# A change to a kernel

A Trainium2 kernel in raw Bass. Each change is traced through the code before it is run; then its result is given, and at the end why.

## The inputs

The reference program's inputs, by name, type and shape:

~~~text
r_dense: float32 [512, 128]
ids: int32 [512, 26]
tbl_0: float32 [1250, 128]
tbl_1: float32 [12500, 128]
tbl_2: float32 [125000, 128]
tbl_3: float32 [1000, 128]
tbl_4: float32 [1250, 128]
tbl_5: float32 [12500, 128]
tbl_6: float32 [1250, 128]
tbl_7: float32 [12500, 128]
tbl_8: float32 [1000, 128]
tbl_9: float32 [1000, 128]
tbl_10: float32 [12500, 128]
tbl_11: float32 [1000, 128]
tbl_12: float32 [12500, 128]
tbl_13: float32 [1000, 128]
tbl_14: float32 [1250, 128]
tbl_15: float32 [1250, 128]
tbl_16: float32 [1250, 128]
tbl_17: float32 [12500, 128]
tbl_18: float32 [1000, 128]
tbl_19: float32 [1250, 128]
tbl_20: float32 [12500, 128]
tbl_21: float32 [1250, 128]
tbl_22: float32 [1250, 128]
tbl_23: float32 [1250, 128]
tbl_24: float32 [12500, 128]
tbl_25: float32 [1250, 128]
W_top1: float32 [479, 512]
b_top1: float32 [512]
W_top2: float32 [512, 256]
b_top2: float32 [256]
W_top3: float32 [256, 1]
~~~

## The kernel

This version passes the check below. Parts that the changes do not touch are left out, as marked.

~~~python
import numpy as np
import concourse.bass as bass
from concourse import mybir
from contextlib import ExitStack
P = 128
B = 512
D = 128
TILES = B // P
ROWS = [1250, 12500, 125000, 1000, 1250, 12500, 1250, 12500, 1000, 1000, 12500, 1000, 12500,
        1000, 1250, 1250, 1250, 12500, 1000, 1250, 12500, 1250, 1250, 1250, 12500, 1250]
TABLES = len(ROWS)
FEATURES = TABLES + 1
HIDDEN1, HIDDEN2 = 512, 256
N1 = HIDDEN1 // P
SELECT_PARTS = 125
SELECTED_COUNT = 13
SELECTED = sorted((f for f in range(TABLES) if ROWS[f] <= 1250), key=lambda f: ROWS[f])[:SELECTED_COUNT]
GATHERED = [f for f in range(TABLES) if f not in SELECTED]
PLACES = [ROWS[f] // SELECT_PARTS for f in SELECTED]
MAX_PLACES = max(PLACES)
CHUNK0 = [sum(PLACES[:k]) for k in range(SELECTED_COUNT + 1)]
ROW0_AT = {n: at for at, n in enumerate(sorted(set(PLACES)))}
GROUP = 4
GROUPS = -(-len(GATHERED) // GROUP)
SLOTS = 32
SLOT_FEATURE = [f + 1 for f in GATHERED] + [f + 1 for f in SELECTED] + [0]
DENSE_SLOT = FEATURES - 1
SELECT_SLOT0 = len(GATHERED)
MOVING = FEATURES - 1
FOUR = P // SLOTS
BATCH = 8
BATCHES = P // (BATCH * FOUR)
TWO = 2
PAIR_COLUMNS = TWO * MOVING
GRAM_BANKS = 4
assert BATCH * PAIR_COLUMNS <= 512
HALF = SLOTS // 2
WIDE = MOVING - HALF + 1
NARROW = HALF - 1
TAIL_COLUMNS = HALF - WIDE
BIAS_AT = WIDE * SLOTS
PACKED = 3 * P
assert BIAS_AT < PACKED and TAIL_COLUMNS * (TAIL_COLUMNS + 1) // 2 <= HALF
def packed_at(j):
    if j >= HALF:
        return SLOTS * (j - HALF)
    if j > TAIL_COLUMNS:
        w = HALF - j
        return SLOTS * w + HALF + w
    return HALF + j * (j - 1) // 2
PAIR_CHUNKS = PACKED // P
DENSE_CHUNK = PAIR_CHUNKS
CHUNKS1 = PAIR_CHUNKS + 1
WARM_UP_PRODUCTS = 3, 2
ONEHOTS = 12
IDS_BUFFERS = 3
SPREAD_FIRST = 3
PART_BUFFERS = 3
AHEAD = 2
RAW_BUFFERS = 3
WEIGHT_LOADS = 3
W1_HALVES = 1, 0
WEIGHT_COLS = CHUNKS1 * HIDDEN1 // 2
LOADS = SELECTED_COUNT + WEIGHT_LOADS
EARLY = 2 * P
LATE_PARTS = 2
ROWS_BEHIND = 2
DIRECT = 2
PAIR_TILES = 2
LAST = TILES - 1
PAIRS = TILES // PAIR_TILES
SAMPLES = PAIR_TILES * P
BANKS1 = 2
BLOCKS = N1 // BANKS1
N2 = HIDDEN2 // P
assert BLOCKS * SAMPLES == 512 and N2 == 2
def raw_landed_at(n):
    return sum(32 if m < SELECTED_COUNT else 16 for m in range(n % RAW_BUFFERS, n + 1, RAW_BUFFERS))
def behind_pe(gather):
    return min(12 * gather // 5 - 12, CHUNK0[-1])
def late_places(part):
    return range(PLACES[-1] * part // LATE_PARTS, PLACES[-1] * (part + 1) // LATE_PARTS)
def schedule():
    order = [("keep_warm", WARM_UP_PRODUCTS[0])] + [("spread_ids", k) for k in range(SPREAD_FIRST)]
    order.append(("keep_warm", WARM_UP_PRODUCTS[1]))
    for k in range(SELECTED_COUNT):
        if k == 4:
            order.append(("dense_high", 0))
        order += [("select", k), ("rows", 1 if k >= ROWS_BEHIND else 0)]
    P0, P1, P2, P3 = ([("products", BATCHES * t + n) for n in range(BATCHES)] for t in range(TILES))
    row = ("rows", 1)
    order += [
        ("weights_in", 0), ("dense_low", 0),
        ("select_late", 0), P0[0], row, ("weights_in", 1),
        ("select_late", 1), P0[1], row,
        P0[2], P0[3], ("pack", 0), P1[0], row,
        P1[1], ("pack_act", 0), ("weights_in", 2), P1[2],
        P1[3], ("pack", 1), ("pairsT", 0), row,
        P2[0], ("pack_act", 1), P2[1], ("dense", 0), ("pairsT", 1),
        P2[2], ("layer1", 0), row,
        P2[3], ("pack", 2),
        P3[0], ("pack_act", 2), P3[1], ("dense", 1), ("pairsT", 2),
        P3[2], P3[3], ("pack", 3), ("pack_act", 3), ("layer2", 0),
        ("pairsT", 3), ("scores", 0), ("layer1", 1), ("layer2", 1), ("scores", 1),
    ]
    group = 0
    for step, n in order:
        if step == "rows":
            for group in range(group, group + n):
                yield step, group
            group += n > 0
        else:
            yield step, n
SCHEDULE = list(schedule())
assert [n for step, n in SCHEDULE if step == "rows"] == list(range(GROUPS * TILES))
def build(nc, idx, ids_by_table, dense_t, tables, w1, w2, b2, w3, out):
    fp32, fp32r, i32 = mybir.dt.float32, mybir.dt.float32r, mybir.dt.int32
    ALU, ACT = mybir.AluOpType, mybir.ActivationFunctionType
    with ExitStack() as ctx:
        def sb(name, shape, dt=fp32):
            return ctx.enter_context(nc.sbuf_tensor(name, shape, dt))
        def sem(name):
            return ctx.enter_context(nc.semaphore(name))
        idx_sb = sb("idx_sb", [P, TILES, TABLES], i32)
        ids_rel = sb("ids_rel", [P, IDS_BUFFERS, B])
        minus_row0 = sb("minus_row0", [P, len(ROW0_AT)])
# ... lines 127 to 129 left out
        table_h = sb("table_h", [P, PART_BUFFERS, MAX_PLACES, D], fp32r)
        table_l = sb("table_l", [P, PART_BUFFERS, MAX_PLACES, D], fp32r)
        onehot = sb("onehot", [P, ONEHOTS, B], fp32r)
# ... lines 133 to 139 left out
        ids_16_stored = nc.dram_tensor("ids_16_stored", (SELECTED_COUNT, B), mybir.dt.int16).ap()
        ids_all = sb("ids_all", [P, IDS_BUFFERS, B], mybir.dt.int16)
        ids_rows = sb("ids_rows", [SELECTED_COUNT, B], i32)
        ids_rows_r = sb("ids_rows_r", [P, B], fp32r)
        ones_at = sb("ones_at", [P, SELECTED_COUNT], fp32r)
# ... lines 145 to 150 left out
        w2_h, w2_l = (onehot[:, at:at + N1 // 2, :].rearrange("p c (u n) -> p (c u) n", n=HIDDEN2)
                      for at in (0, N1 // 2))
        h1T_h, h1T_l = (onehot[:, at:at + N1 // 2, :].rearrange("p c (u n) -> p (c u) n", n=SAMPLES)
                        for at in (N1, N1 + N1 // 2))
        b2_w3 = sb("b2_w3", [P, 2, N2])
        h2T = sb("h2T", [P, N2, SAMPLES])
        y_row = sb("y_row", [1, B])
        sums = ctx.enter_context(nc.psum_tensor("sums", [P, 2, 512], fp32))
        rowsT = ctx.enter_context(nc.psum_tensor("rowsT", [P, GROUP, P], fp32))
        mlpT = ctx.enter_context(nc.psum_tensor("mlpT", [P, 512], fp32))
        gram = ctx.enter_context(nc.psum_tensor("gram", [P, GRAM_BANKS, 512], fp32))
        idx_landed = sem("idx_landed")
        ids_rows_landed = sem("ids_rows_landed")
# ... lines 164 to 169 left out
        ids_spread = sem("ids_spread")
# ... lines 171 to 178 left out
        row0_ready = sem("row0_ready")
        ids_rel_done = sem("ids_rel_done")
# ... lines 181 to 183 left out
        load_low = sem("load_low")
        dense_copied = sem("dense_copied")
        dense_high = sem("dense_high")
        dense_low = sem("dense_low")
        onehot_built = sem("onehot_built")
        chunk_selected = sem("chunk_selected")
        late_selected = sem("late_selected")
        late_copied = sem("late_copied")
        selected_copied = sem("selected_copied")
        rows_turned = sem("rows_turned")
        rows_copied = sem("rows_copied")
        products_done = sem("products_done")
        low_quadrants_copied = sem("low_quadrants_copied")
        high_quadrants_copied = sem("high_quadrants_copied")
# ... lines 198 to 209 left out
        h2_by_dve = sem("h2_by_dve")
        y_summed = sem("y_summed")
        y_done = sem("y_done")
        stored = [sem(f"stored{t}") for t in range(PAIRS)]
        def slot_view(slot, samples=slice(0, B)):
            return featT[:, samples.start // P:samples.stop // P, :, :, slot].rearrange("p t g b -> p t b g")
        def by_sample(x):
            return x.rearrange("p (t b g) -> p t b g", b=FOUR, g=P // FOUR)
        def group_slots(m):
            return range(GROUP * (m % GROUPS), min(GROUP * (m % GROUPS) + GROUP, len(GATHERED)))
        def high_low(n):
            if n < SELECTED_COUNT:
                first = DIRECT if n == 0 else 0
                return [x[0:SELECT_PARTS, n % PART_BUFFERS, first:PLACES[n], :].rearrange("p r d -> p (r d)")
                        for x in (table_h, table_l)] + [SELECT_PARTS, first * D, PLACES[n] * D]
            n -= SELECTED_COUNT
            if n < 2:
                half = slice(W1_HALVES[n] * CHUNKS1 // 2, (W1_HALVES[n] + 1) * CHUNKS1 // 2)
                return [x[:, half, :].rearrange("p c n -> p (c n)") for x in (w1_h, w1_l)] + [P, 0, WEIGHT_COLS]
            return [x.rearrange("p c n -> p (c n)") for x in (w2_h, w2_l)] + [P, 0, N1 * HIDDEN2]
        def pairsT(t):
            bank = mlpT[:, 0:PACKED] if t < LAST else gram[:, 0, 0:PACKED]
            return bank.rearrange("p (c b) -> p c b", b=P)
        def pairs_of(x, t):
            return x[:, :, P * (t % PAIR_TILES):P * (t % PAIR_TILES + 1)]
        def hidden1(g):
            return [x[:, BLOCKS * g:BLOCKS * (g + 1), :].rearrange("p c b -> p (c b)") for x in (h1T_h, h1T_l)]
        def hidden2(o):
            return (rowsT[:, 0:SAMPLES // P, :].rearrange("p f b -> p (f b)"), mlpT[:, 0:SAMPLES])[o]
        score = rowsT[0:1, 0:SAMPLES // P, :].rearrange("p f b -> p (f b)")
        def table_parts(n, first=0, end=MAX_PLACES):
            cols = slice(first * D, min(end, PLACES[n]) * D)
            src = tables[SELECTED[n]].rearrange("(p r) d -> p (r d)", r=PLACES[n])
            return [(raw[lo:hi, n % RAW_BUFFERS, cols], src[lo:hi, cols]) for lo, hi in ((0, 112), (112, SELECT_PARTS))]
        block = ctx.enter_context(nc.Block())
        @block.sync
        def _(sp):
            sp.dma_start(ids_rows[:], ids_by_table).then_inc(ids_rows_landed, 16)
            for n in range(LOADS):
                buf = n % RAW_BUFFERS
                if n == AHEAD:
                    sp.wait_ge(ids_16_ready, 1)
                    sp.dma_start(ids_16_stored, ids_16[:]).then_inc(ids_16_out, 16)
                if SPREAD_FIRST <= n < SELECTED_COUNT:
                    if n == SPREAD_FIRST:
                        sp.wait_ge(ids_16_out, 16)
                    if n >= SPREAD_FIRST + IDS_BUFFERS:
                        sp.wait_ge(ids_rel_done, n - IDS_BUFFERS + 1)
                    sp.dma_start(ids_all[:, n % IDS_BUFFERS, :], ids_16_stored[n:n + 1, :].broadcast_to([P, B])
                                 ).then_inc(ids_landed[n % IDS_BUFFERS], 16)
                if n == 0:
                    for dst, src in table_parts(0, end=DIRECT):
                        sp.dma_start(dst, src).then_inc(first_places_landed, 16)
                    for dst, src in table_parts(0, first=DIRECT):
                        sp.dma_start(dst, src).then_inc(raw_landed[0], 16)
                    continue
                if n >= RAW_BUFFERS:
                    sp.wait_ge(load_low, n - RAW_BUFFERS + 1)
                if n == RAW_BUFFERS:
                    sp.wait_ge(chunk_selected, DIRECT)
                if n < SELECTED_COUNT:
                    for dst, src in table_parts(n):
                        sp.dma_start(dst, src).then_inc(raw_landed[buf], 16)
                elif n < SELECTED_COUNT + 2:
                    half = W1_HALVES[n - SELECTED_COUNT]
                    sp.dma_start(raw[:, buf, 0:WEIGHT_COLS], w1[:, WEIGHT_COLS * half:WEIGHT_COLS * (half + 1)]
                                 ).then_inc(raw_landed[buf], 16)
                else:
                    sp.dma_start(raw[:, buf, 0:N1 * HIDDEN2], w2).then_inc(raw_landed[buf], 16)
                if n == 3:
                    sp.dma_start(denseT[:], dense_t).then_inc(dense_landed, 16)
            for at, x in enumerate((b2, w3)):
                sp.dma_start(b2_w3[:, at, :], x.rearrange("o (c p) -> p (o c)", p=P), allow_slow_non_contiguous=True
                             ).then_inc(b2_w3_landed, 16)
            out_by_pair = out.rearrange("(t b) o -> t o b", b=SAMPLES)
            for n in range(PAIRS):
                sp.wait_ge(y_done, n + 1)
                sp.dma_start(out_by_pair[n], y_row[:, SAMPLES * n:SAMPLES * (n + 1)]).then_inc(stored[n], 16)
            for n in range(PAIRS):
                sp.wait_ge(stored[n], 16)
        @block.gpsimd
        def _(pool):
            nc.gpsimd.iota(partition[:], pattern=[[1, 1]], base=0, channel_multiplier=1,
                           allow_small_or_imprecise_dtypes=True).then_inc(partition_ready, 1)
            nc.gpsimd.memset(identity[:], 0.0).then_inc(identity_zeroed, 1)
            pool.wait_ge(identity_zeroed, 1)
            nc.gpsimd.affine_select(out=identity[:], in_=identity[:], compare_op=ALU.not_equal, fill=1.0, base=0,
                                    pattern=[[-1, P]], channel_multiplier=1).then_inc(identity_ready, 1)
            pool.wait_ge(idx_landed, 16)
            for t in range(TILES):
                for s, f in enumerate(GATHERED):
                    if t >= 1:
                        pool.wait_ge(rows_landed[s], 16 * t)
                    if t >= 2:
                        pool.wait_ge(rows_turned, GROUPS * (t - 2) + s // GROUP + 1)
                    chunks = behind_pe(len(GATHERED) * t + s)
                    if chunks > 0:
                        pool.wait_ge(chunk_selected, chunks)
                    pool.indirect_dma_start(
                        rows[:, t % 2, s, :], None, tables[f],
                        bass.IndirectOffsetOnAxis(ap=idx_sb[:, t, f:f + 1], axis=0)).then_inc(rows_landed[s], 16)
        def copy_batch(copy, n, quadrants):
            t, batch = divmod(n, BATCHES)
            for b in quadrants:
                rows_of_b = slice(SLOTS * b, SLOTS * (b + 1))
                blocks = gram[rows_of_b, n % GRAM_BANKS, 0:BATCH * PAIR_COLUMNS].rearrange(
                    "p (g k) -> p g k", k=PAIR_COLUMNS)
                src = blocks[:, :, MOVING * (b % TWO):MOVING * (b % TWO + 1)].rearrange("p g j -> p j g")
                last = copy(products[rows_of_b, t % 2, :, BATCH * batch:BATCH * (batch + 1)], src)
            return last
        def pack_narrow(copy, t, columns):
            for j in columns:
                last = copy(packed[:, t % 2, packed_at(j):packed_at(j) + j], narrow[:, j - 1, 0:j])
            return last
        @block.scalar
        def _(act):
            def load_in(n):
                high, _, parts, first, cols = high_low(n)
                act.wait_ge(raw_landed[n % RAW_BUFFERS], raw_landed_at(n))
                if PART_BUFFERS <= n < SELECTED_COUNT:
                    act.wait_ge(chunk_selected, CHUNK0[n - PART_BUFFERS + 1])
                elif n == LOADS - 1:
                    act.wait_ge(late_selected, PLACES[-1])
                nc.scalar.copy(high, raw[0:parts, n % RAW_BUFFERS, first:cols]).then_inc(load_high, 1)
            def ids_in(k):
                buf, at = k % IDS_BUFFERS, ROW0_AT[PLACES[k]]
                if k < SPREAD_FIRST:
                    act.wait_ge(ids_spread, k + 1)
                    ids = gram[0:SELECT_PARTS, k, :]
                else:
                    act.wait_ge(ids_landed[buf], 16 * len(range(SPREAD_FIRST + (k - SPREAD_FIRST) % IDS_BUFFERS, k + 1,
                                                                IDS_BUFFERS)))
                    ids = ids_all[0:SELECT_PARTS, buf, :]
                if k >= IDS_BUFFERS:
                    act.wait_ge(onehot_built, CHUNK0[k - IDS_BUFFERS + 1])
                nc.scalar.activation(ids_rel[0:SELECT_PARTS, buf, :], ids, ACT.Identity,
                                     bias=minus_row0[0:SELECT_PARTS, at:at + 1]).then_inc(ids_rel_done, 1)
            act.dma_start(idx_sb[:], idx.rearrange("p (t f) -> p t f", t=TILES)).then_inc(idx_landed, 16)
            act.wait_ge(partition_ready, 1)
            for places, at in ROW0_AT.items():
                nc.scalar.activation(minus_row0[:, at:at + 1], partition[:], ACT.Identity,
                                     scale=-float(places)).then_inc(row0_ready, 1)
            act.wait_ge(row0_ready, len(ROW0_AT))
            for k in range(AHEAD):
                ids_in(k)
                load_in(k)
            for step, n in SCHEDULE:
                if step == "select":
                    if n + AHEAD < SELECTED_COUNT:
                        ids_in(n + AHEAD)
                        load_in(n + AHEAD)
                    act.wait_ge(chunk_selected, CHUNK0[n + 1])
                    samples = slice(0, B if n < SELECTED_COUNT - 1 else EARLY)
                    nc.scalar.copy(slot_view(SELECT_SLOT0 + n, samples), by_sample(sums[:, n % 2, samples])
                                   ).then_inc(selected_copied, 1)
                elif step == "select_late" and n == LATE_PARTS - 1:
                    act.wait_ge(late_selected, PLACES[-1])
                    nc.scalar.copy(slot_view(SELECT_SLOT0 + SELECTED_COUNT - 1, slice(EARLY, B)),
                                   by_sample(sums[:, SELECTED_COUNT % 2, EARLY:B])).then_inc(late_copied, 1)
                elif step == "dense_high":
                    act.wait_ge(dense_landed, 16)
                    nc.scalar.copy(dense_h[:], denseT[:]).then_inc(dense_high, 1)
                    nc.scalar.copy(slot_view(DENSE_SLOT), by_sample(denseT[:])).then_inc(dense_copied, 1)
                elif step == "weights_in":
                    load_in(SELECTED_COUNT + n)
                elif step == "rows":
                    slots = group_slots(n)
                    act.wait_ge(rows_turned, n + 1)
                    dst = featT[:, n // GROUPS, :, :, slots[0]:slots[-1] + 1]
                    nc.scalar.copy(dst.rearrange("p g b f -> p f b g"),
                                   rowsT[:, 0:len(slots), :].rearrange("p f (b g) -> p f b g", b=FOUR)
                                   ).then_inc(rows_copied, 1)
                elif step == "products":
                    act.wait_ge(products_done, n + 1)
                    if n // BATCHES >= 2:
                        act.wait_ge(narrow_turned, n // BATCHES - 1)
                    copy_batch(nc.scalar.copy, n, (0, 1)).then_inc(low_quadrants_copied, 1)
                elif step == "pack_act":
                    act.wait_ge(narrow_turned, n + 1)
                    act.wait_ge(wide_turned, n + 1)
                    pack_narrow(nc.scalar.copy, n, range(2, HALF, 2)).then_inc(packed_by_act, 1)
                elif step == "pairsT":
                    if n >= PAIR_TILES:
                        act.wait_ge(h1_summed, BANKS1 * (n // PAIR_TILES))
                    act.wait_ge(pairs_turned, n + 1)
                    nc.scalar.copy(pairs_of(pairs_h, n), pairsT(n)).then_inc(pairs_high, 1)
                elif step == "layer1":
                    for g in range(BANKS1):
                        act.wait_ge(h1_summed, BANKS1 * n + g + 1)
                        if n >= 1:
                            act.wait_ge(h2_summed, N2 * n)
                        nc.scalar.activation(hidden1(g)[0], sums[:, g, :], ACT.Relu).then_inc(h1_high, 1)
                elif step == "layer2":
                    if n == 0:
                        act.wait_ge(b2_w3_landed, 32)
                    else:
                        act.wait_ge(y_summed, n)
                    act.wait_ge(h2_summed, N2 * n + 1)
                    nc.scalar.activation(h2T[:, 0, :], hidden2(0), ACT.Relu, bias=b2_w3[:, 0, 0:1]).then_inc(h2_by_act, 1)
                elif step == "scores":
                    act.wait_ge(y_summed, n + 1)
                    nc.scalar.copy(y_row[:, SAMPLES * n:SAMPLES * (n + 1)], score).then_inc(y_done, 1)
        @block.vector
        def _(dve):
            def load_in(n):
                high, low, parts, first, cols = high_low(n)
                if PART_BUFFERS <= n < SELECTED_COUNT:
                    dve.wait_ge(chunk_selected, CHUNK0[n - PART_BUFFERS + 1])
                elif n == LOADS - 1:
                    dve.wait_ge(late_selected, PLACES[-1])
                dve.wait_ge(load_high, n + 1)
                nc.vector.tensor_tensor(low, raw[0:parts, n % RAW_BUFFERS, first:cols], high.bitcast(fp32),
                                        ALU.subtract).then_inc(load_low, 1)
            def build_onehots(k, places):
                for c in places:
                    n = CHUNK0[k] + c
                    if n >= ONEHOTS:
                        dve.wait_ge(chunk_selected, n - ONEHOTS + 1)
                    nc.vector.tensor_scalar(onehot[0:SELECT_PARTS, n % ONEHOTS, :],
                                            ids_rel[0:SELECT_PARTS, k % IDS_BUFFERS, :], float(c), None,
                                            ALU.is_equal).then_inc(onehot_built, 1)
            nc.vector.memset(packed[:, :, BIAS_AT:], 0.0).then_inc(packed_set, 1)
            dve.wait_ge(packed_set, 1)
            nc.vector.memset(packed[:, :, BIAS_AT:BIAS_AT + 1], 1.0).then_inc(packed_set, 1)
            nc.vector.memset(ids_rows_r[:].bitcast(fp32), 0.0).then_inc(ids_rows_zeroed, 1)
            dve.wait_ge(identity_ready, 1)
            nc.vector.tensor_copy(ones_at[:], identity[:, 0:SELECTED_COUNT]).then_inc(ones_ready, 1)
            dve.wait_ge(ids_rows_zeroed, 1)
            dve.wait_ge(ids_rows_landed, 16)
            nc.vector.tensor_copy(ids_rows_r[0:SELECTED_COUNT, :], ids_rows[:]).then_inc(ids_rows_ready, 1)
            nc.vector.tensor_copy(ids_16[:], ids_rows[:]).then_inc(ids_16_ready, 1)
            for step, n in SCHEDULE:
                if step == "select":
                    dve.wait_ge(ids_rel_done, n + 1)
                    middle = PLACES[n] // 2
                    build_onehots(n, range(middle))
                    if n == 0:
                        load_in(0)
                        build_onehots(n, range(middle, PLACES[n]))
                    if n + 1 < SELECTED_COUNT:
                        load_in(n + 1)
                    if n >= 1:
                        build_onehots(n, range(middle, PLACES[n]))
                    if n == SELECTED_COUNT - 1:
                        nc.vector.memset(featT[:].rearrange("p t g b s -> p (t g b) s")[:, :, FEATURES:SLOTS], 0.0
                                         ).then_inc(padding_set, 1)
                elif step == "dense_low":
                    dve.wait_ge(dense_high, 1)
                    nc.vector.tensor_tensor(dense_l[:], denseT[:], dense_h[:].bitcast(fp32),
                                            ALU.subtract).then_inc(dense_low, 1)
                elif step == "weights_in":
                    load_in(SELECTED_COUNT + n)
                elif step == "products":
                    dve.wait_ge(products_done, n + 1)
                    if n // BATCHES >= 2:
                        dve.wait_ge(narrow_turned, n // BATCHES - 1)
                    copy_batch(nc.vector.tensor_copy, n, (2, 3)).then_inc(high_quadrants_copied, 1)
                elif step == "pack":
                    dve.wait_ge(low_quadrants_copied, BATCHES * (n + 1))
                    dve.wait_ge(high_quadrants_copied, BATCHES * (n + 1))
                    if n >= 2:
                        dve.wait_ge(pairs_turned, n - 1)
                    nc.vector.transpose(packed[:, n % 2, 0:BIAS_AT],
                                        products[:, n % 2, HALF - 1:, :].rearrange("p j g -> p (j g)")
                                        ).then_inc(wide_turned, 1)
                    if n >= 1:
                        dve.wait_ge(packed_by_act, n)
                        dve.wait_ge(packed_by_dve, n)
                    nc.vector.transpose(narrow[:].rearrange("p j i -> p (j i)"),
                                        products[:, n % 2, 0:HALF - 1, :].rearrange("p j g -> p (j g)")
                                        ).then_inc(narrow_turned, 1)
                    dve.wait_ge(wide_turned, n + 1)
                    dve.wait_ge(narrow_turned, n + 1)
                    pack_narrow(nc.vector.tensor_copy, n, range(1, HALF, 2)).then_inc(packed_by_dve, 1)
# ... lines 484 to 493 left out
                elif step == "layer2":
                    if n == 0:
                        dve.wait_ge(b2_w3_landed, 32)
                    else:
                        dve.wait_ge(y_summed, n)
                    dve.wait_ge(h2_summed, N2 * n + 2)
                    nc.vector.tensor_scalar(h2T[:, 1, :], hidden2(1), b2_w3[:, 0, 1:2], 0.0, ALU.add, ALU.max
                                            ).then_inc(h2_by_dve, 1)
        @block.tensor
        def _(pe):
            def layer1_block(u):
                return sums[:, u // BLOCKS, SAMPLES * (u % BLOCKS):SAMPLES * (u % BLOCKS + 1)]
            groups_turned = layers2_done = pairs_begun = 0
            for step, n in SCHEDULE:
                if step == "keep_warm":
                    pe.wait_ge(identity_ready, 1)
                    for _ in range(n):
                        nc.tensor.matmul(rowsT[:, 0, :], identity[:], identity[:], start=True, stop=True)
                elif step == "spread_ids":
                    if n == 0:
                        pe.wait_ge(ones_ready, 1)
                        pe.wait_ge(ids_rows_ready, 1)
                    nc.tensor.matmul(gram[:, n, :], ones_at[:, n:n + 1].broadcast_to([P, P]),
                                     ids_rows_r[:], start=True, stop=True).then_inc(ids_spread, 1)
                elif step == "select":
                    if n >= 1:
                        pe.wait_ge(load_low, n + 1)
                    if n >= 2:
                        pe.wait_ge(selected_copied, n - 1)
                    for c in range(PLACES[n]):
                        m = CHUNK0[n] + c
                        samples = slice(0, B if n < SELECTED_COUNT - 1 else EARLY)
                        dst, hot = sums[:, n % 2, samples], onehot[0:SELECT_PARTS, m % ONEHOTS, samples]
                        if m == 0:
                            pe.wait_ge(first_places_landed, 32)
                        if m == DIRECT:
                            pe.wait_ge(load_low, 1)
                        pe.wait_ge(onehot_built, m + 1)
                        if m < DIRECT:
                            nc.tensor.matmul(dst, raw[0:SELECT_PARTS, 0, D * c:D * (c + 1)], hot.bitcast(fp32),
                                             start=(c == 0), stop=False).then_inc(chunk_selected, 1)
                        else:
                            nc.tensor.matmul(dst, table_h[0:SELECT_PARTS, n % PART_BUFFERS, c, :], hot,
                                             start=(c == 0), stop=False)
                            nc.tensor.matmul(dst, table_l[0:SELECT_PARTS, n % PART_BUFFERS, c, :], hot,
                                             start=False, stop=(c == PLACES[n] - 1)).then_inc(chunk_selected, 1)
                elif step == "select_late":
                    if n == 0:
                        pe.wait_ge(selected_copied, SELECTED_COUNT - 1)
                    for c in late_places(n):
                        hot = onehot[0:SELECT_PARTS, (CHUNK0[-2] + c) % ONEHOTS, EARLY:B]
                        dst = sums[:, SELECTED_COUNT % 2, EARLY:B]
                        for part in (table_h, table_l):
                            last = nc.tensor.matmul(
                                dst, part[0:SELECT_PARTS, (SELECTED_COUNT - 1) % PART_BUFFERS, c, :], hot,
                                start=(c == 0 and part is table_h), stop=(c == PLACES[-1] - 1 and part is table_l))
                        last.then_inc(late_selected, 1)
                elif step == "rows":
                    t = n // GROUPS
                    if n == 0:
                        pe.wait_ge(identity_ready, 1)
                    else:
                        pe.wait_ge(rows_copied, n)
                    for i, s in enumerate(group_slots(n)):
                        pe.wait_ge(rows_landed[s], 16 * (t + 1))
                        last = nc.tensor.transpose(rowsT[:, i, :], rows[:, t % 2, s, :], identity[:])
                    last.then_inc(rows_turned, 1)
                    groups_turned = n + 1
                elif step == "products":
                    t, batch = divmod(n, BATCHES)
                    if n == 0:
                        pe.wait_ge(selected_copied, SELECTED_COUNT)
                        pe.wait_ge(dense_copied, 1)
                        pe.wait_ge(padding_set, 1)
                        pe.wait_ge(ids_rel_done, SELECTED_COUNT)
                    if n == BATCHES * EARLY // P:
                        pe.wait_ge(late_copied, 1)
                    if batch == 0:
                        pe.wait_ge(rows_copied, GROUPS * (t + 1))
                    if n >= GRAM_BANKS:
                        pe.wait_ge(low_quadrants_copied, n - GRAM_BANKS + 1)
                        pe.wait_ge(high_quadrants_copied, n - GRAM_BANKS + 1)
                    for m in range(BATCH):
                        for half in range(FOUR // TWO):
# ... lines 578 to 580 left out
                            last = nc.tensor.matmul(
                                dst.rearrange("p (b j) -> p b j", b=TWO),
                                two.rearrange("p b s -> p (b s)"), two[:, :, 1:FEATURES], start=True, stop=True)
                    last.then_inc(products_done, 1)
                elif step == "dense":
                    if n == 0:
                        pe.wait_ge(dense_low, 1)
                        pe.wait_ge(late_copied, 1)
                        pe.wait_ge(load_low, SELECTED_COUNT + 1)
                    else:
                        pe.wait_ge(h1_low, BANKS1 * n)
                    d_h, d_l = (x[:, SAMPLES * n:SAMPLES * (n + 1)] for x in (dense_h, dense_l))
                    for u in range(N1):
                        w_h, w_l = (x[:, DENSE_CHUNK, P * u:P * (u + 1)] for x in (w1_h, w1_l))
# ... lines 595 to 597 left out
                elif step == "pairsT":
# ... lines 599 to 604 left out
                    if layers2_done >= 1 and n < LAST:
                        pe.wait_ge(h2_by_dve, layers2_done)
                    for c in range(PAIR_CHUNKS):
                        last = nc.tensor.transpose(pairsT(n)[:, c, :], packed[:, n % 2, P * c:P * (c + 1)], identity[:])
                    last.then_inc(pairs_turned, 1)
                    pairs_begun = n + 1
                elif step == "layer1":
# ... lines 612 to 628 left out
                elif step == "layer2":
# ... lines 630 to 632 left out
                    else:
                        pe.wait_ge(y_done, n)
                    pe.wait_ge(pairs_low, pairs_begun)
                    for g in range(BANKS1):
                        units = range(BLOCKS * g, BLOCKS * (g + 1))
                        for o in range(N2):
# ... lines 639 to 643 left out
                            if g == BANKS1 - 1:
                                pe.wait_ge(h1_low, BANKS1 * (n + 1))
                                for u in range(N1):
                                    last = nc.tensor.matmul(hidden2(o), w2_h[:, u, P * o:P * (o + 1)], h1T_l[:, u, :],
                                                            start=False, stop=(u == N1 - 1))
                                last.then_inc(h2_summed, 1)
                    layers2_done = n + 1
                elif step == "scores":
                    if n == 0:
                        pe.wait_ge(b2_w3_landed, 32)
                    pe.wait_ge(h2_by_act, n + 1)
                    nc.tensor.matmul(score, b2_w3[:, 1, 0:1], h2T[:, 0, :], start=True, stop=False)
                    pe.wait_ge(h2_by_dve, n + 1)
                    nc.tensor.matmul(score, b2_w3[:, 1, 1:2], h2T[:, 1, :], start=False, stop=True
                                     ).then_inc(y_summed, 1)
def pair_row(a, b):
    return a * (FEATURES - 1) - a * (a - 1) // 2 + (b - a - 1)
def arrange_w1(w, b):
    arranged = np.zeros((CHUNKS1 * P, HIDDEN1), w.dtype)
    for j in range(1, FEATURES):
        for i in range(j):
            arranged[packed_at(j) + i] = w[pair_row(*sorted((SLOT_FEATURE[i], SLOT_FEATURE[j])))]
    arranged[BIAS_AT] = b
    arranged[DENSE_CHUNK * P:] = w[FEATURES * (FEATURES - 1) // 2:]
    return arranged.reshape(CHUNKS1, P, HIDDEN1).transpose(1, 0, 2).reshape(P, CHUNKS1 * HIDDEN1)
def kernel(**inputs):
    import concourse.bacc as bacc
    from concourse.bass_utils import run_bass_kernel_spmd
    ids, dense = np.asarray(inputs["ids"]), np.asarray(inputs["r_dense"])
# ... lines 673 to 685 left out
    aps = {name: nc.dram_tensor(name, a.shape, mybir.dt.from_np(a.dtype), kind="ExternalInput").ap()
           for name, a in host.items()}
    out = nc.dram_tensor("y_out", (B, 1), mybir.dt.float32, kind="ExternalOutput").ap()
# ... lines 689 to 692 left out
~~~

## The check

Each version is built for the chip and then run in the instruction-level simulator with its race detector on. The run must end, and the outputs must be finite and agree with the reference within bounds. A version can fail by a data race, a semaphore race, a deadlock, NaN or inf, wrong values, a read of memory that it has not written, or a refusal by the build. The simulator fills memory that was never written with NaN and refuses most reads of bytes that still belong to an earlier tile.

## Change 1, to the kernel above

~~~diff
--- before.py
+++ after.py
@@ -51,7 +51,8 @@
 PAIR_CHUNKS = PACKED // P
 DENSE_CHUNK = PAIR_CHUNKS
 CHUNKS1 = PAIR_CHUNKS + 1
-WARM_UP_PRODUCTS = 3, 2
+WARM_UP_PRODUCTS = 3
+HEAD = 2
 ONEHOTS = 12
 IDS_BUFFERS = 3
 SPREAD_FIRST = 3
@@ -62,10 +63,9 @@
 W1_HALVES = 1, 0
 WEIGHT_COLS = CHUNKS1 * HIDDEN1 // 2
 LOADS = SELECTED_COUNT + WEIGHT_LOADS
-EARLY = 2 * P
-LATE_PARTS = 2
+ACT_SAMPLES = 2 * P
 ROWS_BEHIND = 2
-DIRECT = 2
+DIRECT = 3
 PAIR_TILES = 2
 LAST = TILES - 1
 PAIRS = TILES // PAIR_TILES
@@ -78,11 +78,8 @@
     return sum(32 if m < SELECTED_COUNT else 16 for m in range(n % RAW_BUFFERS, n + 1, RAW_BUFFERS))
 def behind_pe(gather):
     return min(12 * gather // 5 - 12, CHUNK0[-1])
-def late_places(part):
-    return range(PLACES[-1] * part // LATE_PARTS, PLACES[-1] * (part + 1) // LATE_PARTS)
 def schedule():
-    order = [("keep_warm", WARM_UP_PRODUCTS[0])] + [("spread_ids", k) for k in range(SPREAD_FIRST)]
-    order.append(("keep_warm", WARM_UP_PRODUCTS[1]))
+    order = [("keep_warm", WARM_UP_PRODUCTS)] + [("spread_ids", k) for k in range(SPREAD_FIRST)]
     for k in range(SELECTED_COUNT):
         if k == 4:
             order.append(("dense_high", 0))
@@ -90,13 +87,11 @@
     P0, P1, P2, P3 = ([("products", BATCHES * t + n) for n in range(BATCHES)] for t in range(TILES))
     row = ("rows", 1)
     order += [
-        ("weights_in", 0), ("dense_low", 0),
-        ("select_late", 0), P0[0], row, ("weights_in", 1),
-        ("select_late", 1), P0[1], row,
-        P0[2], P0[3], ("pack", 0), P1[0], row,
-        P1[1], ("pack_act", 0), ("weights_in", 2), P1[2],
-        P1[3], ("pack", 1), ("pairsT", 0), row,
-        P2[0], ("pack_act", 1), P2[1], ("dense", 0), ("pairsT", 1),
+        P0[0], ("weights_in", 0), ("dense_low", 0), row, P0[1], ("weights_in", 1), P0[2], row,
+        P0[3], ("pack", 0), P1[0], P1[1], row,
+        ("pack_act", 0), ("weights_in", 2), P1[2],
+        P1[3], ("pack", 1), ("pairsT", 0),
+        P2[0], ("pack_act", 1), P2[1], ("dense", 0), row, ("pairsT", 1),
         P2[2], ("layer1", 0), row,
         P2[3], ("pack", 2),
         P3[0], ("pack_act", 2), P3[1], ("dense", 1), ("pairsT", 2),
@@ -154,7 +149,8 @@
                         for at in (N1, N1 + N1 // 2))
         b2_w3 = sb("b2_w3", [P, 2, N2])
         h2T = sb("h2T", [P, N2, SAMPLES])
-        y_row = sb("y_row", [1, B])
+        y_row = sb("y_row", [1, SAMPLES])
+        y_col = sb("y_col", [P, PAIR_TILES])
         sums = ctx.enter_context(nc.psum_tensor("sums", [P, 2, 512], fp32))
         rowsT = ctx.enter_context(nc.psum_tensor("rowsT", [P, GROUP, P], fp32))
         mlpT = ctx.enter_context(nc.psum_tensor("mlpT", [P, 512], fp32))
@@ -187,8 +183,7 @@
         dense_low = sem("dense_low")
         onehot_built = sem("onehot_built")
         chunk_selected = sem("chunk_selected")
-        late_selected = sem("late_selected")
-        late_copied = sem("late_copied")
+        last_copied_by_dve = sem("last_copied_by_dve")
         selected_copied = sem("selected_copied")
         rows_turned = sem("rows_turned")
         rows_copied = sem("rows_copied")
@@ -237,6 +232,7 @@
         def hidden2(o):
             return (rowsT[:, 0:SAMPLES // P, :].rearrange("p f b -> p (f b)"), mlpT[:, 0:SAMPLES])[o]
         score = rowsT[0:1, 0:SAMPLES // P, :].rearrange("p f b -> p (f b)")
+        score_col = rowsT[:, 0, 0:PAIR_TILES]
         def table_parts(n, first=0, end=MAX_PLACES):
             cols = slice(first * D, min(end, PLACES[n]) * D)
             src = tables[SELECTED[n]].rearrange("(p r) d -> p (r d)", r=PLACES[n])
@@ -281,10 +277,11 @@
             for at, x in enumerate((b2, w3)):
                 sp.dma_start(b2_w3[:, at, :], x.rearrange("o (c p) -> p (o c)", p=P), allow_slow_non_contiguous=True
                              ).then_inc(b2_w3_landed, 16)
-            out_by_pair = out.rearrange("(t b) o -> t o b", b=SAMPLES)
-            for n in range(PAIRS):
-                sp.wait_ge(y_done, n + 1)
-                sp.dma_start(out_by_pair[n], y_row[:, SAMPLES * n:SAMPLES * (n + 1)]).then_inc(stored[n], 16)
+            sp.wait_ge(y_done, 1)
+            sp.dma_start(out[0:SAMPLES, :].rearrange("(t p) o -> p (t o)", p=P), y_col[:],
+                         allow_slow_non_contiguous=True).then_inc(stored[0], 16)
+            sp.wait_ge(y_done, 2)
+            sp.dma_start(out[SAMPLES:B, :].rearrange("b o -> o b"), y_row[:]).then_inc(stored[1], 16)
             for n in range(PAIRS):
                 sp.wait_ge(stored[n], 16)
         @block.gpsimd
@@ -329,7 +326,7 @@
                 if PART_BUFFERS <= n < SELECTED_COUNT:
                     act.wait_ge(chunk_selected, CHUNK0[n - PART_BUFFERS + 1])
                 elif n == LOADS - 1:
-                    act.wait_ge(late_selected, PLACES[-1])
+                    act.wait_ge(chunk_selected, CHUNK0[-1])
                 nc.scalar.copy(high, raw[0:parts, n % RAW_BUFFERS, first:cols]).then_inc(load_high, 1)
             def ids_in(k):
                 buf, at = k % IDS_BUFFERS, ROW0_AT[PLACES[k]]
@@ -359,13 +356,9 @@
                         ids_in(n + AHEAD)
                         load_in(n + AHEAD)
                     act.wait_ge(chunk_selected, CHUNK0[n + 1])
-                    samples = slice(0, B if n < SELECTED_COUNT - 1 else EARLY)
+                    samples = slice(0, B if n < SELECTED_COUNT - 1 else ACT_SAMPLES)
                     nc.scalar.copy(slot_view(SELECT_SLOT0 + n, samples), by_sample(sums[:, n % 2, samples])
                                    ).then_inc(selected_copied, 1)
-                elif step == "select_late" and n == LATE_PARTS - 1:
-                    act.wait_ge(late_selected, PLACES[-1])
-                    nc.scalar.copy(slot_view(SELECT_SLOT0 + SELECTED_COUNT - 1, slice(EARLY, B)),
-                                   by_sample(sums[:, SELECTED_COUNT % 2, EARLY:B])).then_inc(late_copied, 1)
                 elif step == "dense_high":
                     act.wait_ge(dense_landed, 16)
                     nc.scalar.copy(dense_h[:], denseT[:]).then_inc(dense_high, 1)
@@ -408,7 +401,7 @@
                     nc.scalar.activation(h2T[:, 0, :], hidden2(0), ACT.Relu, bias=b2_w3[:, 0, 0:1]).then_inc(h2_by_act, 1)
                 elif step == "scores":
                     act.wait_ge(y_summed, n + 1)
-                    nc.scalar.copy(y_row[:, SAMPLES * n:SAMPLES * (n + 1)], score).then_inc(y_done, 1)
+                    nc.scalar.copy(*((y_col[:], score_col) if n == 0 else (y_row[:], score))).then_inc(y_done, 1)
         @block.vector
         def _(dve):
             def load_in(n):
@@ -416,7 +409,7 @@
                 if PART_BUFFERS <= n < SELECTED_COUNT:
                     dve.wait_ge(chunk_selected, CHUNK0[n - PART_BUFFERS + 1])
                 elif n == LOADS - 1:
-                    dve.wait_ge(late_selected, PLACES[-1])
+                    dve.wait_ge(chunk_selected, CHUNK0[-1])
                 dve.wait_ge(load_high, n + 1)
                 nc.vector.tensor_tensor(low, raw[0:parts, n % RAW_BUFFERS, first:cols], high.bitcast(fp32),
                                         ALU.subtract).then_inc(load_low, 1)
@@ -440,9 +433,17 @@
             nc.vector.tensor_copy(ids_16[:], ids_rows[:]).then_inc(ids_16_ready, 1)
             for step, n in SCHEDULE:
                 if step == "select":
+                    if n == 0:
+                        dve.wait_ge(ids_spread, 1)
+                        dve.wait_ge(row0_ready, len(ROW0_AT))
+                        at = ROW0_AT[PLACES[0]]
+                        for c in range(HEAD):
+                            nc.vector.tensor_scalar(onehot[0:SELECT_PARTS, c, :], gram[0:SELECT_PARTS, 0, :],
+                                                    minus_row0[0:SELECT_PARTS, at:at + 1], float(c), ALU.add,
+                                                    ALU.is_equal).then_inc(onehot_built, 1)
                     dve.wait_ge(ids_rel_done, n + 1)
                     middle = PLACES[n] // 2
-                    build_onehots(n, range(middle))
+                    build_onehots(n, range(HEAD if n == 0 else 0, middle))
                     if n == 0:
                         load_in(0)
                         build_onehots(n, range(middle, PLACES[n]))
@@ -453,6 +454,10 @@
                     if n == SELECTED_COUNT - 1:
                         nc.vector.memset(featT[:].rearrange("p t g b s -> p (t g b) s")[:, :, FEATURES:SLOTS], 0.0
                                          ).then_inc(padding_set, 1)
+                        dve.wait_ge(chunk_selected, CHUNK0[-1])
+                        samples = slice(ACT_SAMPLES, B)
+                        nc.vector.tensor_copy(slot_view(SELECT_SLOT0 + n, samples), by_sample(sums[:, n % 2, samples])
+                                              ).then_inc(last_copied_by_dve, 1)
                 elif step == "dense_low":
                     dve.wait_ge(dense_high, 1)
                     nc.vector.tensor_tensor(dense_l[:], denseT[:], dense_h[:].bitcast(fp32),
@@ -522,8 +527,7 @@
                         pe.wait_ge(selected_copied, n - 1)
                     for c in range(PLACES[n]):
                         m = CHUNK0[n] + c
-                        samples = slice(0, B if n < SELECTED_COUNT - 1 else EARLY)
-                        dst, hot = sums[:, n % 2, samples], onehot[0:SELECT_PARTS, m % ONEHOTS, samples]
+                        dst, hot = sums[:, n % 2, :], onehot[0:SELECT_PARTS, m % ONEHOTS, :]
                         if m == 0:
                             pe.wait_ge(first_places_landed, 32)
                         if m == DIRECT:
@@ -537,17 +541,6 @@
                                              start=(c == 0), stop=False)
                             nc.tensor.matmul(dst, table_l[0:SELECT_PARTS, n % PART_BUFFERS, c, :], hot,
                                              start=False, stop=(c == PLACES[n] - 1)).then_inc(chunk_selected, 1)
-                elif step == "select_late":
-                    if n == 0:
-                        pe.wait_ge(selected_copied, SELECTED_COUNT - 1)
-                    for c in late_places(n):
-                        hot = onehot[0:SELECT_PARTS, (CHUNK0[-2] + c) % ONEHOTS, EARLY:B]
-                        dst = sums[:, SELECTED_COUNT % 2, EARLY:B]
-                        for part in (table_h, table_l):
-                            last = nc.tensor.matmul(
-                                dst, part[0:SELECT_PARTS, (SELECTED_COUNT - 1) % PART_BUFFERS, c, :], hot,
-                                start=(c == 0 and part is table_h), stop=(c == PLACES[-1] - 1 and part is table_l))
-                        last.then_inc(late_selected, 1)
                 elif step == "rows":
                     t = n // GROUPS
                     if n == 0:
@@ -566,8 +559,8 @@
                         pe.wait_ge(dense_copied, 1)
                         pe.wait_ge(padding_set, 1)
                         pe.wait_ge(ids_rel_done, SELECTED_COUNT)
-                    if n == BATCHES * EARLY // P:
-                        pe.wait_ge(late_copied, 1)
+                    if n == BATCHES * ACT_SAMPLES // P:
+                        pe.wait_ge(last_copied_by_dve, 1)
                     if batch == 0:
                         pe.wait_ge(rows_copied, GROUPS * (t + 1))
                     if n >= GRAM_BANKS:
@@ -585,7 +578,8 @@
                 elif step == "dense":
                     if n == 0:
                         pe.wait_ge(dense_low, 1)
-                        pe.wait_ge(late_copied, 1)
+                        pe.wait_ge(selected_copied, SELECTED_COUNT)
+                        pe.wait_ge(last_copied_by_dve, 1)
                         pe.wait_ge(load_low, SELECTED_COUNT + 1)
                     else:
                         pe.wait_ge(h1_low, BANKS1 * n)
@@ -652,10 +646,19 @@
                     if n == 0:
                         pe.wait_ge(b2_w3_landed, 32)
                     pe.wait_ge(h2_by_act, n + 1)
-                    nc.tensor.matmul(score, b2_w3[:, 1, 0:1], h2T[:, 0, :], start=True, stop=False)
-                    pe.wait_ge(h2_by_dve, n + 1)
-                    nc.tensor.matmul(score, b2_w3[:, 1, 1:2], h2T[:, 1, :], start=False, stop=True
-                                     ).then_inc(y_summed, 1)
+                    if n == 0:
+                        pe.wait_ge(h2_by_dve, 1)
+                        for o in range(N2):
+                            for t in range(PAIR_TILES):
+                                last = nc.tensor.matmul(score_col[:, t:t + 1], h2T[:, o, P * t:P * (t + 1)],
+                                                        b2_w3[:, 1, o:o + 1], start=(o == 0 and t == 0),
+                                                        stop=(o == N2 - 1 and t == PAIR_TILES - 1))
+                        last.then_inc(y_summed, 1)
+                    else:
+                        nc.tensor.matmul(score, b2_w3[:, 1, 0:1], h2T[:, 0, :], start=True, stop=False)
+                        pe.wait_ge(h2_by_dve, n + 1)
+                        nc.tensor.matmul(score, b2_w3[:, 1, 1:2], h2T[:, 1, :], start=False, stop=True
+                                         ).then_inc(y_summed, 1)
 def pair_row(a, b):
     return a * (FEATURES - 1) - a * (a - 1) // 2 + (b - a - 1)
 def arrange_w1(w, b):
~~~

### Trace

1. The hunks in order.
- Constants: `WARM_UP_PRODUCTS = 3`, `HEAD = 2`, `ACT_SAMPLES = 256` replaces `EARLY`, `DIRECT` 2 → 3; `late_places` is removed.
- `schedule`: the second `keep_warm` and both `select_late` steps are removed; the tail is reordered.
- Buffers: `y_row` becomes `[1, 256]`, new `y_col` `[128, 2]`; `last_copied_by_dve` replaces `late_selected` and `late_copied`; `score_col = rowsT[:, 0, 0:2]`.
- SP: two stores, from `y_col` and `y_row`, gated by `y_done` 1 and 2.
- ACT: the last `load_in` waits on `chunk_selected`; the last select copies `sums[:, 0, 0:256]`; the late copy is removed; `scores` copies to `y_col` or `y_row`.
- DVE: the same wait swap; two head one-hots read from `gram[0:125, 0, :]`; a new copy of `sums[:, n % 2, 256:512]`.
- PE: select writes all 512 columns; `select_late` is removed; waits change in `products` and `dense`; pair 0 scores go into `score_col`.

2. Constants. `ROWS` holds six tables of 1000 rows and eleven of 1250. `SELECTED` takes the six and seven of the eleven, so `PLACES` = 8 ×6, then 10 ×7. `CHUNK0[1]` = 8 and `CHUNK0[-1]` = 48 + 70 = 118. `GATHERED` has 13 tables, `GROUPS` = 4, so 16 row groups. The select loop yields rows for k = 2..12, which is 11. The new tail holds five `row` entries: after `dense_low`, after `P0[2]`, after `P1[1]`, after `("dense", 0)`, after `("layer1", 0)`. The total is 16, as the assert demands.

3. Deadlock in the new order? `products` with `batch == 0` waits for `rows_copied >= 4 * (t + 1)`. P0[0] needs 4 and P1[0] needs 8, with 11 issued in the select loop. P2[0] needs 12, with 14 issued by then. P3[0] needs 16, and the last `row` precedes `P2[3]`. `("dense", 0)` needs `load_low >= 14`, raised by `weights_in 0` earlier on DVE. The DVE wait `chunk_selected >= 118` follows its own last `build_onehots`, so PE has all 118 one-hots. No cycle appears.

4. The head one-hots. PE writes `gram[:, 0, :]` in `spread_ids 0` and increments `ids_spread`. `gram` is `[P, 4, 512]` fp32, so `gram[:, 0, :]` is 2 KiB per partition, one whole bank. Two readers follow.
- ACT: `act.wait_ge(row0_ready, len(ROW0_AT))`, then in `ids_in(0)` `act.wait_ge(ids_spread, k + 1)` and `activation` from `gram[0:SELECT_PARTS, k, :]`, incrementing `ids_rel_done`.
- DVE, new: `dve.wait_ge(ids_spread, 1)`, `dve.wait_ge(row0_ready, len(ROW0_AT))`, then two `tensor_scalar` reads of `gram[0:SELECT_PARTS, 0, :]`.

Does anything order the two readers? Both wait for `ids_spread >= 1` and `row0_ready >= 2`, and nothing more. `dve.wait_ge(ids_rel_done, n + 1)` stands after the head loop, so it does not gate those reads. ACT's wait on `onehot_built` applies only for `k >= IDS_BUFFERS`, so not for k = 0. Both read partitions 0–124, all four quadrants of the bank. The Trainium skill, "PSUM — Partial Sum Buffer", states that two engines on one bank and quadrant at once raise a collision error, a ScalarE read against a VectorE read included, and that colliding readers mostly get wrong data. The pair is released by the same increment, so this is an unordered PSUM bank conflict at the start of the kernel.

5. The rest of the head block. The operands are one PSUM tensor input, an fp32 SBUF pointer scalar `minus_row0[0:125, 0:1]` and an immediate, all legal for VectorE. `minus_row0` is written by ACT before `row0_ready` reaches 2. The value is `(id − 8p) == c`, the quantity that `ids_rel` carries for table 0. Counts: 2 head increments, then `range(2, 4)`, then `range(4, 8)`, giving 8 = `CHUNK0[1]` in order of m. PE rewrites `gram` bank 0 at P0[0] after `padding_set`, which DVE raises far later, so that overwrite is ordered.

6. The last select, n = 12. PE writes `sums[:, 0, :]`, one bank, and brings `chunk_selected` to 118.
- ACT: `act.wait_ge(chunk_selected, CHUNK0[n + 1])` is 118, then the copy from `sums[:, 0, 0:256]`.
- DVE: `dve.wait_ge(chunk_selected, CHUNK0[-1])` is 118, then the copy from `sums[:, 0, 256:512]`.

Does the split by columns keep them apart? Both halves lie in one bank on all 128 partitions. The same page says a different address in the same bank and quadrant still collides. Neither engine waits on `selected_copied` or `last_copied_by_dve` before its copy. The removed version put the late half in `sums[:, 13 % 2]`, bank 1, and ACT read both halves. This is a second unordered bank conflict, met after step 4's.

7. Removed waits. `select_late` carried `selected_copied >= 12` for its own writes to bank 1, which are gone. `late_selected` guarded `w2_h`/`w2_l`, views of `onehot`; `chunk_selected >= 118` fires on the last matmul that reads `onehot`, and matmuls complete in program order, so the replacement covers it. `late_copied` guarded `featT` tiles 2–3 and `sums`: `products` n = 4·256/128 = 8 now waits on `last_copied_by_dve`, and `dense 0` waits on both copies before writing `sums`.

8. `DIRECT = 3`. SP loads columns 0:384 under `first_places_landed` (32) and 384:1024 under `raw_landed[0]`. PE reads `raw` for m = 0, 1, 2 and waits `load_low >= 1` at m = 3. `high_low(0)` fills places 3..7. SP refills `raw` buffer 0 at n = 3 after `chunk_selected >= DIRECT`. The `load_low` wait at m = 3 needs DVE's `load_in(0)`, which comes after four one-hots and depends on no PE progress. Consistent.

9. Scores of pair 0. Four matmuls write `score_col` in the order (o, t) = (0,0), (0,1), (1,0), (1,1). The first has `start=True` with 128 output partitions, clearing the bits of the whole bank; (0,1) overwrites column 1; o = 1 accumulates in both columns. ACT read `hidden2(0)` in that bank before `h2_by_act >= 1`. `layer2 1` rewrites it after `pe.wait_ge(y_done, n)`. `y_col[p, t]` is sample 128t + p, matching `"(t p) o -> p (t o)"`. `y_row` is written once, after `y_summed >= 2`, and stored after `y_done >= 2`.

10. The row group after `("dense", 0)` and the one after `("layer1", 0)` write `rowsT` behind `rows_copied >= n`. The waits that guard `rowsT` for `layer2 0` are in lines left out.

11. Weighing. Counts, values and operands hold in steps 2, 3, 5, 7, 8 and 9. Two PSUM accesses by ACT and DVE lack any ordering: the reads of `gram` bank 0 in step 4, met first, and the reads of `sums` bank 0 in step 6. The missing order is the same on every schedule. The check is expected to fail with a data race in the form of a PSUM bank conflict, first on `gram[0:125, 0, :]`.

Verdict before the run: it fails with a data race (chance of passing: 7 in 100).

### Result

The version failed with a data race.

~~~text
PsumBankConflict: PSUM bank conflict (core 0): DVE READ(gram) and the earlier Activation READ(gram) both use PSUM bank 4, partitions 0-31, and nothing orders them: the earlier instruction is Activation instruction #4 and engine DVE is only synchronized with Activation instructions through #3.
Prior Instruction I-411 : ACT Activation wait:S[ids_spread]>=1 out=[dt.float32@ids_rel_set:[[1536, 125], [1, 512]]] in=[dt.float32@gram_set:[[2048, 125], [1, 512]], dt.float32@minus_row0_set:[[2, 125], [1, 1]], 1, 0] func=ActivationFunctionType.Identity  update:S[ids_rel_done]++1
Current Instruction I-686 : DVE TensorScalarPtr wait:S[row0_ready]>=2 out=[dt.float32r@onehot_set:[[6144, 125], [1, 512]]] in=[dt.float32@gram_set:[[2048, 125], [1, 512]], dt.float32@minus_row0_set:[[2, 125], [1, 1]], 0] op0=AluOpType.add reverse0=False op1=AluOpType.is_equal reverse1=False apply_transpose=False is_tensor_scalar_addr=False is_scalar_tensor_tensor=False is_tensor_tensor_scan=False negate_second_output=False  update:S[onehot_built]++1
~~~

## Trying a fix

Step 4 names it: DVE I-686 and Activation I-411 both read `gram` in PSUM bank 4, partitions 0-31, unordered. ACT must wait for `HEAD` one-hots, which keeps the early head start. Step 6's twin in `sums` needs DVE's copy behind ACT's, since `products` 0 needs ACT's half first.

~~~diff
--- before.py
+++ after.py
@@ -333,4 +333,6 @@
                 if k < SPREAD_FIRST:
                     act.wait_ge(ids_spread, k + 1)
+                    if k == 0:
+                        act.wait_ge(onehot_built, HEAD)
                     ids = gram[0:SELECT_PARTS, k, :]
                 else:
@@ -456,4 +458,5 @@
                                          ).then_inc(padding_set, 1)
                         dve.wait_ge(chunk_selected, CHUNK0[-1])
+                        dve.wait_ge(selected_copied, SELECTED_COUNT)
                         samples = slice(ACT_SAMPLES, B)
                         nc.vector.tensor_copy(slot_view(SELECT_SLOT0 + n, samples), by_sample(sums[:, n % 2, samples])
~~~

ACT now reads `gram` bank 0 only after both head reads, and DVE reads `sums` only after ACT's thirteenth copy. Neither wait closes a cycle: ACT raises `row0_ready` before its new wait, and its last select copy needs no later DVE work. `onehot_built` cannot pass 2 before `ids_rel_done` is raised. The remaining risk is a hazard in the reordered tail that rests on left-out lines; it weighs little against the two ordered pairs. Chance of passing: 88 in 100.

The patched version passed the check.

The run confirms both added waits as a set; neither was run alone, nor the patched version on a chip. The patch cures the fault, giving up the overlap of the two `gram` readers and of the two last `sums` copies; `HEAD` and the column split stay. "ACT must wait" is too strong: separate banks would also do. So is "needs DVE's copy behind ACT's": either order separates them.

## Why change 1 failed

The rule comes from the Trainium skill, "PSUM — Partial Sum Buffer": two engines on one bank and quadrant at once collide, read against read included. Waiting on the same producer does not order the readers. A chip would be harmed when the reads overlap, with status 1004 and mostly wrong data (not run). Before the change, ACT alone read both banks at these stages.

The trace in hindsight. The forecast was right, and step 4 decided it. Step 8 is false where it says DVE's `load_in(0)` "depends on no PE progress": it follows `dve.wait_ge(ids_spread, 1)`, raised by PE's `spread_ids 0`, which precedes the select steps, so no cycle arises. The counts 118, 16, 14 and 8 recount correctly. Step 6's conflict was not reached by the failing run; the patched version orders that pair. Step 10 rested on left-out lines and said so; the pass, with that schedule unchanged, shows no checker fault on `rowsT`.

To carry over. When a change gives a PSUM bank an access, read or write, from another engine, check that a semaphore orders the two accesses against each other or that they use different banks or quadrants; a shared wait on the producer or a split by columns within the bank does not separate them.
